# A change to a kernel

A Trainium2 kernel in raw Bass. Each change is traced through the code before it is run; then its result is given, and at the end why.

## The inputs

From the reference program:

~~~python
kernel_name = 'mk_xattn_ffn_d4_seqx_r8_1b00a1'
~~~

The reference program's inputs, by name, type and shape:

~~~text
x: float32 [32, 56, 128]
ctx_1024: float32 [32, 1500, 128]
mask_BxS2_ik0: int32 [32, 1500]
mask_BxS2_bk0: bool [32, 1500]
L0_xattn_Wq: float32 [128, 128]
L0_xattn_bq: float32 [128]
L0_xattn_Wk: float32 [128, 128]
L0_xattn_bk: float32 [128]
L0_ffn_gate_w: float32 [8, 128]
L0_ffn_gate_b: float32 [8]
L0_ffn_w1: float32 [8, 512, 128]
L0_ffn_b1: float32 [8, 512]
L0_ffn_w2: float32 [8, 128, 512]
L0_ffn_b2: float32 [8, 128]
L1_xattn_Wq: float32 [128, 128]
L1_xattn_bq: float32 [128]
L1_xattn_Wk: float32 [128, 128]
L1_xattn_bk: float32 [128]
L1_xattn_Wv: float32 [128, 128]
L1_xattn_bv: float32 [128]
L1_xattn_Wo: float32 [128, 128]
L1_xattn_bo: float32 [128]
L1_ffn_gate_w: float32 [128, 8]
L1_ffn_gate_b: float32 [8]
L1_ffn_w1: float32 [8, 128, 512]
L1_ffn_b1: float32 [8, 512]
L1_ffn_w2: float32 [8, 512, 128]
L1_ffn_b2: float32 [8, 128]
L2_xattn_w_q: float32 [128, 128]
L2_xattn_w_k: float32 [128, 128]
L2_xattn_w_v: float32 [128, 128]
L2_xattn_w_o: float32 [128, 128]
L2_ffn_w1: float32 [128, 512]
L2_ffn_b1: float32 [512]
L2_ffn_w2: float32 [512, 128]
L2_ffn_b2: float32 [128]
L3_xattn_ln_x_w: float32 [128]
L3_xattn_ln_x_b: float32 [128]
L3_xattn_ln_l_w: float32 [128]
L3_xattn_ln_l_b: float32 [128]
L3_xattn_Wq: float32 [128, 512]
L3_xattn_Wkv: float32 [128, 1024]
L3_xattn_q_scale: float32 [64]
L3_xattn_k_scale: float32 [64]
L3_xattn_Wo: float32 [512, 128]
L3_xattn_ln_o_w: float32 [128]
L3_xattn_ln_o_b: float32 [128]
L3_ffn_gate_w: float32 [2, 128]
L3_ffn_w1: float32 [2, 128, 512]
L3_ffn_b1: float32 [2, 512]
L3_ffn_w2: float32 [2, 512, 128]
L3_ffn_b2: float32 [2, 128]
L3_ffn_sw1: float32 [128, 512]
L3_ffn_sb1: float32 [512]
L3_ffn_sw2: float32 [512, 128]
L3_ffn_sb2: float32 [128]
~~~

## The kernel

This version passes the check below. Parts that the changes do not touch are left out, as marked.

~~~python
from contextlib import ExitStack
import concourse.bass as bass
from concourse import mybir
F32 = mybir.dt.float32
F32R = mybir.dt.float32r
I32 = mybir.dt.int32
ALU = mybir.AluOpType
ACT = mybir.ActivationFunctionType
AX = mybir.AxisListType
B, SQ, D = 32, 56, 128
SK = 1500
KT = 12
KP = SK // KT
TOK = B * SQ
NCH = 4
CH = TOK // NCH
NKC = 3
KC = SK // NKC
E, HID = 8, 512
HT = HID // D
TT = TOK // D
# ... lines 22 to 25 left out
HQ = H16 * SQ
RW = 2 * SQ
RT = HQ // RW
H8, DH = 8, 64
HQ3 = H8 * SQ
LN_EPS, L2_EPS = 1e-5, 1e-12
MAGIC = 12582912.0
MASKED = -1e9
# ... lines 34 to 40 stand in the diff
def one_ahead(eng, first, step, last):
    first(0, 0, 0)
    step(0, 0, 0)
    step(1, 1, 0)
    with eng.Fori(1, B // 2 - 1) as j:
        step(j * 2, 0, j)
        step(j * 2 + 1, 1, j)
    step(B - 2, 0, B // 2 - 1)
# ... lines 49 to 53 left out
def wait(eng, sem, value):
    if not isinstance(value, int) or value > 0:
        eng.wait_ge(sem, value)
def plain(eng, s):
    eng.wait_ge(s.x_loaded, 16)
def start_at_one(nc, sems):
    with nc.Block() as block:
        @block.sync
        def _(sp):
            for sem in sems:
                sp.sem_inc(sem, 1)
def clear(nc, sems):
    with nc.Block() as block:
        @block.gpsimd
        def _(pool):
            for sem in sems:
                pool.sem_clear(sem)
def batch_of(b):
    return bass.ds(b * SQ, SQ)
def setup(nc, s, a):
    zeroed, consts_made = s.zeroed, s.consts_made
    with nc.Block() as block:
        @block.sync
        def _(sp):
            sp.dma_start(s.x_T[:, :], a["x_T"]).then_inc(s.x_loaded, 16)
            sp.wait_ge(s.x_loaded, 16)
        @block.gpsimd
        def _(pool):
            nc.gpsimd.memset(s.ident[:, :], 0.0).then_inc(zeroed, 1)
            pool.wait_ge(zeroed, 1)
            nc.gpsimd.affine_select(out=s.ident[:, :], in_=s.ident[:, :], compare_op=ALU.not_equal, fill=1.0,
                                    base=0, pattern=[[-1, D]], channel_multiplier=1).then_inc(consts_made, 1)
        @block.vector
        def _(dve):
            nc.vector.memset(s.ones[:, :], 1.0).then_inc(consts_made, 1)
# ... lines 89 to 91 left out
def layer_norm(nc, s, name, src, dst, weight=None, bias=None, add_to=None, on_sync=None, on_pool=None,
# ... lines 93 to 97 left out
    tiles = [list(range(4 * c, min(4 * c + 4, TT))) for c in range(NCH)]
    def cols(t, c):
        return t[:, tiles[c][0] * D:(tiles[c][-1] + 1) * D]
    with ExitStack() as ctx:
# ... lines 102 to 133 left out
        def _(act):
            for c in range(NCH):
                act.wait_ge(s.centred, n0 + c + 1)
                nc.scalar.activation(cols(squares, c), cols(dst, c), ACT.Square).then_inc(s.squared, 1)
# ... lines 138 to 141 left out
            else:
                nc.scalar.activation(rstd[:, :], s.ps[:, NCH, 0:TT], ACT.Sqrt, bias=s.eps[:, 0:1]).then_inc(s.std_made, 1)
        @block.vector
        def _(dve):
            for c in range(NCH):
                dve.wait_ge(s.means_made, n0 + c + 1)
                nc.vector.tensor_tensor(cols(dst, c), cols(src, c), bank(c), ALU.subtract).then_inc(s.centred, 1)
# ... lines 149 to 195 left out
def attention_one_head(nc, s, a, norm):
# ... lines 197 to 199 left out
    with ExitStack() as ctx:
        def sb(name, shape, dt=F32):
            return ctx.enter_context(nc.sbuf_tensor(f"a0_{name}", shape, dt))
        sems = []
        def sem(name):
            sems.append(ctx.enter_context(nc.semaphore(f"a0_{name}")))
            return sems[-1]
# ... lines 207 to 216 left out
        weights_loaded, padded, q_made, q_taken, qk_made, qk_taken, qbk_made, qbk_taken = (
            sem(n) for n in ("weights_loaded", "padded", "q_made", "q_taken", "qk_made", "qk_taken", "qbk_made",
                             "qbk_taken"))
# ... lines 220 to 223 left out
        probs_turned, turned_taken, mixed, scaled, out_turned, added, stats_made = (
# ... lines 225 to 261 left out
        def _(pe):
# ... lines 263 to 301 left out
            def mix(j):
# ... lines 303 to 307 left out
                for t in range(KT):
                    if t % TG == 0:
                        pe.wait_ge(turned_taken, j * NKC + t // TG + 1)
                    for u in range(2):
                        mm = nc.tensor.matmul(s.ps[QP * u:QP * u + QP, 6, 0:D], probs_T[:, t, QP * u:QP * u + QP],
                                              ctx_N[(2 * j + u) % NB][:, t, :], start=(t == 0), stop=(t == KT - 1),
                                              skip_group_check=True)
                mm.then_inc(mixed, 1)
            def turn_out(j):
                pe.wait_ge(scaled, j + 1)
                if j:
                    pe.wait_ge(added, j)
                nc.tensor.transpose(s.ps[:, 7, 0:D], out[:, :], s.ident[:, :]).then_inc(out_turned, 1)
# ... lines 321 to 330 left out
        def _(act):
            for c in range(NCH):
                act.wait_ge(qk_made, c + 1)
                nc.scalar.activation(qk_pad[:, 8 * c:8 * c + 8, :].rearrange("d b q -> d (b q)"), s.ps[:, 4 + c, :],
                                     ACT.Copy).then_inc(qk_taken, 1)
            for j in range(PAIRS):
# ... lines 337 to 343 left out
                for k in range(NKC):
# ... lines 345 to 347 left out
                    nc.scalar.activation(probs_T[:, k * TG:(k + 1) * TG, :].rearrange("p t q -> p (t q)"),
                                         s.ps[0:KP, 3 + k, :], ACT.Copy).then_inc(turned_taken, 1)
        @block.vector
        def _(dve):
            dve.wait_ge(weights_loaded, 64)
# ... lines 353 to 387 left out
            def add(j):
                dve.wait_ge(out_turned, j + 1)
                cols = s.x_T[:, j * 2 * SQ:(j + 1) * 2 * SQ].rearrange("d (u q) -> d u q", u=2)
                nc.vector.tensor_tensor(cols, cols, s.ps[:, 7, 0:D].rearrange("d (u q) -> d u q", u=2)[:, :, 0:SQ],
                                        ALU.add).then_inc(added, 1)
# ... lines 393 to 404 left out
                if j:
                    add(j - 1)
                if j < PAIRS:
                    take_stats(2 * j)
        batches.close()
        clear(nc, sems)
def mixture(nc, s, a, layer, norm, top2):
# ... lines 412 to 418 stand in the diff
        def sb(name, shape, dt=F32):
            return ctx.enter_context(nc.sbuf_tensor(f"{layer}f_{name}", shape, dt))
        sems = []
        def sem(name):
            sems.append(ctx.enter_context(nc.semaphore(f"{layer}f_{name}")))
            return sems[-1]
        w12 = sb("w12", [D, E * WS])
        by_expert = w12[:, :].rearrange("p (e c) -> p e c", e=E)
        gate_w, gate_b = sb("gate_w", [D, E]), sb("gate_b", [D, E])
        b1, b2 = sb("b1", [D, E, HT]), sb("b2", [E, D])
# ... lines 429 to 437 stand in the diff
        tiles_of = sb("tiles_of", [E, D])
# ... lines 439 to 458 stand in the diff
                .then_inc(weights_loaded, 16)
# ... lines 460 to 484 stand in the diff
            return min(GROUP, TT - c * GROUP)
# ... lines 486 to 516 stand in the diff
                    g = k // GROUP
                    if k % GROUP == 0:
                        pe.wait_ge(slots_T_made, g + 1)
                    if k >= 3:
                        pe.wait_ge(hidden_taken, k - 2)
                    pe.wait_ge(weights_taken, k + 1)
                    for j in range(HT):
                        mm = nc.tensor.matmul(s.ps[:, 2 + k % 3, j * D:(j + 1) * D], weights[k % 3][:, j * D:(j + 1) * D],
                                              slots_T[:, k, :], start=True, stop=True, skip_group_check=True)
                    mm.then_inc(hidden_made, 1)
                def second_product(k):
                    g = k // GROUP
# ... lines 529 to 548 stand in the diff
                    mm = nc.tensor.matmul(s.ps[:, 7, t * E:(t + 1) * E], s.xn[:, t * D:(t + 1) * D], gate_w[:, :],
                                          start=True, stop=True, skip_group_check=True)
                mm.then_inc(logits_made, 1)
                for c in range(NCH):
                    for i in range(tokens(c)):
                        t = c * GROUP + i
                        mm = nc.tensor.transpose(s.ps[:, c, i * D:(i + 1) * D], s.xn[:, t * D:(t + 1) * D], s.ident[:, :])
# ... lines 556 to 567 stand in the diff
                                 skip_group_check=True).then_inc(counted, 1)
                pe.wait_ge(rounded, 2)
                nc.tensor.matmul(s.ps[:, 7, 256:256 + E], tiles_of[:, :], earlier[0:E, 0:E], start=True, stop=True,
                                 skip_group_check=True).then_inc(based, 1)
                nc.tensor.matmul(s.ps[0:E, 7, 384:385], earlier[0:E, 0:E], tiles_of[:, 0:1], start=True, stop=True,
                                 skip_group_check=True).then_inc(based, 1)
                pe.wait_ge(owned, 1)
                nc.tensor.matmul(s.ps[0:1, 7, 448:448 + NS], weights_at[:, :], owner[:, :], start=True, stop=True,
                                 skip_group_check=True).then_inc(offsets_made, 1)
                pe.wait_ge(weights_loaded, 32)
                pe.wait_ge(bias_blocks, 1)
                for n in range(E * HT):
                    e, j = n // HT, n % HT
                    mm = nc.tensor.matmul(s.ps[0:E, 6, 0:D], b1_blocks[:, e, j, :],
# ... lines 582 to 590 stand in the diff
                        first_product(k)
                    if k:
                        second_product(k - 1)
                    if k % GROUP == 0 and k // GROUP + 2 < NG:
                        turn_slots(k // GROUP + 2)
                for c in range(NCH):
                    for i in range(tokens(c)):
                        t = c * GROUP + i
# ... lines 599 to 616 stand in the diff
                for k in range(NS):
                    at = act.value_load(offset[0:1, k:k + 1], min_val=0, max_val=(E - 1) * WS)
                    if k >= 3:
                        act.wait_ge(tile_done, k - 2)
                    nc.scalar.activation(weights[k % 3][:, :], w12[:, bass.ds(at, W2)], ACT.Copy).then_inc(weights_taken, 1)
            @block.vector
            def _(dve):
                count = [0]
                def chain(ins):
# ... lines 626 to 638 stand in the diff
                dve.wait_ge(logits_made, 1)
                dve.wait_ge(gate_loaded, 64)
                chain(nc.vector.tensor_tensor(logits[:, :, :], s.ps[:, 7, 0:TT * E].rearrange("p (t e) -> p t e", e=E),
                                              bcast(gate_b[:, :], TT, 1), ALU.add))
                choose(logits, won)
                picks = won
                if top2:
                    nc.vector.tensor_tensor(best[:, :, :], logits[:, :, :], bcast(row_max[:, :], E, 2), ALU.subtract)\
                        .then_inc(exps_made, 1)
                    chain(nc.vector.scalar_tensor_tensor(logits[:, :, :], won[:, :, :], -1e38, logits[:, :, :],
                                                         ALU.mult, ALU.add))
                    dve.wait_ge(exps_made, 2)
                    choose(logits, second)
                    nc.vector.tensor_tensor(sel[:, :, :], won[:, :, :], second[:, :, :], ALU.add).then_inc(chosen, 1)
                else:
                    nc.vector.tensor_copy(sel[:, :, :], won[:, :, :]).then_inc(chosen, 1)
                dve.wait_ge(chosen, 1)
                nc.vector.tensor_reduce(sel_sum[:, :], sel[:, :, :].rearrange("p t e -> p e t"), AX.X, ALU.add)\
                    .then_inc(chosen, 1)
                if top2:
                    chain(nc.vector.tensor_tensor(eq[:, :, :], second[:, :, :], best[:, :, :], ALU.mult))
                    chain(nc.vector.tensor_reduce(share[:, 1, :], eq[:, :, :], AX.X, ALU.add))
                    chain(nc.vector.tensor_scalar(share[:, 0, :], share[:, 1, :], 1.0, None, ALU.add))
                    chain(nc.vector.reciprocal(share[:, 0, :], share[:, 0, :]))
                    chain(nc.vector.tensor_tensor(share[:, 1, :], share[:, 1, :], share[:, 0, :], ALU.mult))
                dve.wait_ge(counted, 2)
                nc.vector.tensor_scalar(tiles_of[:, :], s.ps[0:E, 5, 0:D], 1.0 / D, (D - 1.0) / (2 * D), ALU.mult, ALU.add)\
                    .then_inc(rounded, 1)
                dve.wait_ge(rounded, 1)
# ... lines 668 to 675 stand in the diff
                    chain(nc.vector.tensor_tensor(eq[:, :, :], picks[:, :, :], place[:, :, :], ALU.mult))
                    chain(nc.vector.tensor_reduce(slot[:, c, :], eq[:, :, :], AX.X, ALU.add))
                    nc.vector.tensor_copy(row_of[:, c, :], slot[:, c, :]).then_inc(rows_ready, 1)
                chain(nc.vector.tensor_copy(first[:, :], s.ps[0:E, 7, 384:385]))
                dve.wait_ge(rounded, 2)
                chain(nc.vector.tensor_tensor(last[:, :], first[:, :], tiles_of[:, 0:1], ALU.add))
                chain(nc.vector.tensor_scalar(begun[:, :], s.ps[0:E, 5, D:D + NS], first[:, 0:1], None, ALU.is_ge))
                chain(nc.vector.tensor_scalar(owner[:, :], s.ps[0:E, 5, D:D + NS], last[:, 0:1], None, ALU.is_ge))
                nc.vector.tensor_tensor(owner[:, :], begun[:, :], owner[:, :], ALU.subtract).then_inc(owned, 1)
                dve.wait_ge(offsets_made, 1)
                nc.vector.tensor_copy(offset[:, :], s.ps[0:1, 7, 448:448 + NS]).then_inc(offset_ready, 1)
                for e in range(E):
                    ins = nc.vector.tensor_copy(b1_blocks[:, e, :, e], b1[:, e, :])
                ins.then_inc(bias_blocks, 1)
# ... lines 690 to 695 stand in the diff
                                          s.ps[:, g % 2, 0:in_group(g) * D]).then_inc(slots_T_made, 1)
                def take_hidden(k):
                    dve.wait_ge(hidden_made, k + 1)
                    if k >= 2:
                        dve.wait_ge(tile_done, k - 1)
                    nc.vector.tensor_tensor(hidden[k % 2][:, :, :],
                                            s.ps[:, 2 + k % 3, :].rearrange("p (j q) -> p j q", j=HT),
                                            bcast(weights[k % 3][:, HID:W2], D, 2), ALU.max).then_inc(hidden_taken, 1)
                def take_y(g):
# ... lines 705 to 713 stand in the diff
                        take_slots(k // GROUP + 2)
                    if k >= GROUP + 1 and (k - GROUP - 1) % GROUP == 0:
                        take_y((k - GROUP - 1) // GROUP)
                done = (NS + 1 - GROUP - 1) // GROUP + 1
# ... lines 718 to 725 stand in the diff
                    nc.vector.scalar_tensor_tensor(back[0][:, t, :], back[1][:, t, :], share[:, 1, t:t + 1], back[0][:, t, :],
                                                   ALU.mult, ALU.add).then_inc(weighed, 1)
                for c in range(NCH):
                    cols = s.x_T[:, c * GROUP * D:(c * GROUP + tokens(c)) * D]
                    dve.wait_ge(back_turned, c + 1)
                    nc.vector.tensor_tensor(cols, cols, s.ps[:, c, 0:tokens(c) * D], ALU.add).then_inc(added, 1)
        clear(nc, sems)
def attention_16_heads(nc, s, a, layer, masked, biased, norm):
# ... lines 734 to 749 left out
    def of_batch(b, items):
        return [(kind, b + ahead, n) for kind, ahead, n in items if 0 <= b + ahead < B]
# ... lines 752 to 760 left out
    place = {item: k for k, item in enumerate(scratch)}
# ... lines 762 to 782 left out
    with ExitStack() as ctx:
        def sb(name, shape, dt=F32, on=ctx):
            return on.enter_context(nc.sbuf_tensor(f"{layer}a_{name}", shape, dt))
        sems = []
        def sem(name):
            sems.append(ctx.enter_context(nc.semaphore(f"{layer}a_{name}")))
            return sems[-1]
# ... lines 790 to 795 left out
        q_dram = nc.dram_tensor(f"{layer}_q", [3, D, TOK], F32, kind="Internal").ap()
        valid = s.xn
        if masked:
            neg_dram = nc.dram_tensor(f"{layer}_neg", [B, 2, SK], F32, kind="Internal").ap()
            valid_dram = nc.dram_tensor(f"{layer}_valid", [B, SK], F32, kind="Internal").ap()
# ... lines 801 to 817 left out
        ones_set, products, scratch_dve, scratch_act = (
            sem(n) for n in ("ones_set", "products", "scratch_dve", "scratch_act"))
        ctx_loaded, terms_loaded = [[sem(f"{what}_loaded{u}") for u in range(2)] for what in ("ctx", "terms")]
        valid_loaded, keys_moved = sem("valid_loaded"), sem("keys_moved")
        neg_moved = [sem(f"neg_moved{n}") for n in range(NKB)]
        k_hi_made, k_lo_made, queries_made, max_made, hi_split, row_moved, scores_made = (
            sem(n) for n in ("k_hi_made", "k_lo_made", "queries_made", "max_made", "hi_split", "row_moved", "scores_made"))
        probs_made, probs_used, acc_taken, normed = (
            sem(n) for n in ("probs_made", "probs_used", "acc_taken", "normed"))
        weights_loaded, mask_loaded, quads_loaded, zeroed, cut, prep, q_product, q_made, q_split = (
            sem(n) for n in ("weights_loaded", "mask_loaded", "quads_loaded", "zeroed", "cut", "prep", "q_product",
                             "q_made", "q_split"))
        q_hi_made = sem("q_hi_made")
        terms_stored, masks_made, masks_stored = (sem(n) for n in ("terms_stored", "masks_made", "masks_stored"))
        N_COLUMNS, N_QUADS = 3 if biased else 0, 8 if biased else 4
        ALL_WEIGHTS = 16 * (3 + N_COLUMNS)
        def load_first(sp):
            sp.dma_start(wq[:, :], a[f"{layer}_WqT"]).then_inc(weights_loaded, 16)
            sp.dma_start(wk[:, :], a[f"{layer}_WkT"]).then_inc(weights_loaded, 16)
            sp.dma_start(wv[:, :], a[f"{layer}_WvT"]).then_inc(weights_loaded, 16)
# ... lines 838 to 850 left out
        def set_first(pool):
# ... lines 852 to 858 left out
            nc.gpsimd.affine_select(out=head_mask[:, :], in_=head_mask[:, :], compare_op=ALU.is_ge, fill=0.0,
                                    base=0, pattern=[[-DK, H16]], channel_multiplier=1).then_inc(cut, 1)
            pool.wait_ge(cut, 1)
            nc.gpsimd.affine_select(out=head_mask[:, :], in_=head_mask[:, :], compare_op=ALU.is_ge, fill=0.0,
                                    base=DK - 1, pattern=[[DK, H16]], channel_multiplier=-1).then_inc(cut, 1)
# ... lines 864 to 876 left out
        def _(sp):
# ... lines 878 to 917 left out
            def store_terms(first, chunks):
                sp.wait_ge(q_split, first + chunks)
                cols = slice(first * CH, (first + chunks) * CH)
# ... lines 921 to 957 left out
        def _(pool):
            def take_keys_lo(b, n):
                cols = key_cols(n)
# ... lines 961 to 983 left out
        def _(pe):
            def keys_product(item):
                kind, b, n = item
# ... lines 987 to 994 left out
            def values_product(item):
                kind, b, n = item
# ... lines 997 to 1001 left out
            def score_rows(item):
                kind, b, n = item
# ... lines 1004 to 1014 left out
            def turn(item):
                kind, b, n = item
# ... lines 1017 to 1019 left out
            def spread_sums(item):
                kind, b, n = item
# ... lines 1022 to 1094 left out
        def _(act):
            def take_keys(item):
                kind, b, n = item
                cols = key_cols(n)
# ... lines 1099 to 1102 left out
            def take_values(item):
                kind, b, n = item
# ... lines 1105 to 1146 left out
        def _(dve):
            def empty_keys(item):
                kind, b, n = item
                cols = key_cols(n)
# ... lines 1151 to 1163 left out
            def empty_rows(item):
                kind, b, n = item
# ... lines 1166 to 1181 left out
            def split_maxima(item):
                kind, b, n = item
# ... lines 1184 to 1191 left out
            def norm(item):
                kind, b, n = item
# ... lines 1194 to 1216 left out
            for c in range(NCH):
                cols = slice(c * CH, (c + 1) * CH)
# ... lines 1219 to 1221 left out
            for c in range(NCH):
                cols = slice(c * CH, (c + 1) * CH)
# ... lines 1224 to 1248 left out
def output_projection(nc, s, name, heads_out, wo_quad, bv_quad, bias):
    with ExitStack() as ctx:
        biased, product_made, added = (ctx.enter_context(nc.semaphore(f"{name}_{n}"))
# ... lines 1252 to 1263 left out
        def _(pool):
            for c in range(NCH):
                cols = heads_out[:, :, c * CH:(c + 1) * CH]
# ... lines 1267 to 1275 left out
def quantized(nc, s, a, norm):
    with ExitStack() as ctx:
        def sb(name, shape, dt=F32):
            return ctx.enter_context(nc.sbuf_tensor(f"q2_{name}", shape, dt))
        def sem(name):
            return ctx.enter_context(nc.semaphore(f"q2_{name}"))
        w1, w2, b1, b2 = sb("w1", [D, HID]), sb("w2", [D, HT, D]), sb("b1", [D, HT]), sb("b2", [D, 1])
        quarter, minus_1024, half_cell = (sb(n, [D, 1]) for n in ("quarter", "minus_1024", "half_cell"))
        h, clamped, cell, over, y0, y1, hq = ([sb(f"{n}{u}", [D, HT, CH]) for u in range(2)]
                                        for n in ("h", "clamped", "cell", "over", "y0", "y1", "hq"))
        out = sb("out", [D, CH])
        weights, ready, hidden_made, scaled, cut, passed, ends, joined, out_made = (
# ... lines 1288 to 1405 left out
def routed(nc, s, a):
    NE = 3
    with ExitStack() as ctx:
        def sb(name, shape, dt=F32):
            return ctx.enter_context(nc.sbuf_tensor(f"r3_{name}", shape, dt))
        def sem(name):
            return ctx.enter_context(nc.semaphore(f"r3_{name}"))
# ... lines 1413 to 1415 left out
        second = sb("second", [D, CH])
# ... lines 1417 to 1422 left out
        ready, gates_made, second_taken, route, hidden_made, hidden_taken, out_made, out_taken = (
# ... lines 1424 to 1489 left out
def attention_latents(nc, s, a):
    with ExitStack() as ctx:
        def sb(name, shape, dt=F32):
            return ctx.enter_context(nc.sbuf_tensor(f"l3_{name}", shape, dt))
        def sem(name):
            return ctx.enter_context(nc.semaphore(f"l3_{name}"))
        NP = 4
# ... lines 1497 to 1509 left out
        loaded, columns_loaded, weights_loaded, others_loaded = (
# ... lines 1511 to 1516 left out
        with ExitStack() as sub:
            def tmp(name, shape, dt=F32):
                return sub.enter_context(nc.sbuf_tensor(f"l3_{name}", shape, dt))
# ... lines 1520 to 1526 left out
            (step, rows_made, squared, reduced, rooted, inverted, q_scaled, turned, q_taken, moved, ctx_std, rstd_made) = (
                sub.enter_context(nc.semaphore(f"l3q_{n}")) for n in
# ... lines 1529 to 1692 left out
        T = KT + 1
# ... lines 1694 to 1696 left out
        def space(name, shape, dt=F32):
            return loop_space.enter_context(nc.sbuf_tensor(f"l3_{name}", shape, dt))
# ... lines 1699 to 1704 left out
        norms = space("norms", [KP, T, H8])
# ... lines 1706 to 1708 left out
        S = [space(f"S{u}", [KP, T, HQ3]) for u in range(2)]
# ... lines 1710 to 1742 left out
        def _(pool):
# ... lines 1744 to 1750 left out
            def split_context(b, g):
                pool.wait_ge(xn_hi_made, b * NG + g + 1)
                cols = slice(g * 4 * KP, (g + 1) * 4 * KP)
# ... lines 1754 to 1784 left out
        def _(pe):
# ... lines 1786 to 1814 left out
            def queries_through_keys(b):
# ... lines 1816 to 1818 left out
                for j in range(NP):
                    mm = nc.tensor.matmul(s.ps[:, 4, j * 2 * SQ:(j + 1) * 2 * SQ], wkT[:, j, :],
                                          q_blocks[:, j, :, :].rearrange("p h q -> p (h q)"), start=True, stop=True,
                                          skip_group_check=True)
# ... lines 1823 to 1873 left out
            def value_product(b):
                pe.wait_ge(inv_sums, b + 1)
                for h in range(H8):
                    r = slice((h % 2) * DH, (h % 2 + 1) * DH)
                    cols = slice((NP + h // 2) * SQ, (NP + h // 2 + 1) * SQ)
# ... lines 1879 to 1928 left out
        def _(act):
# ... lines 1930 to 1937 left out
            def take_context(b):
                if b >= 2:
                    act.wait_ge(raw_made, (b - 1) * T)
                for g in range(NG):
                    cols = slice(g * 4 * KP, (g + 1) * 4 * KP)
# ... lines 1943 to 2004 left out
        def _(dve):
# ... lines 2006 to 2022 left out
            def scale_scores(b, i):
# ... lines 2024 to 2031 left out
                if t < KT:
                    ins = nc.vector.scalar_tensor_tensor(*heads_of, neg_cols[:, b, t:t + 1], factors, ALU.add, ALU.mult)
                else:
                    ins = nc.vector.tensor_tensor(*heads_of, factors, ALU.mult)
# ... lines 2036 to 2051 left out
            def maxima(b):
# ... lines 2053 to 2058 left out
                nc.vector.tensor_tensor(diag[:, :, :], bcast(s.ident[0:2 * SQ, 0:2 * SQ], NP, 1),
                                        bcast(neg_max[:, :], 2 * SQ, 2), ALU.mult).then_inc(diag_made, 1)
# ... lines 2061 to 2066 left out
            def mix(b):
                dve.wait_ge(weighed, b + 1)
# ... lines 2069 to 2083 left out
            def take_output(b):
                dve.wait_ge(y_made, b + 1)
                nc.vector.tensor_scalar(latents[:, b * SQ:(b + 1) * SQ], s.ps[:, 4, 0:SQ], out_bias[:, 0:1], None, ALU.add)\
                    .then_inc(y_taken, 1)
            nc.vector.memset(norms[:, :, :], 1.0).then_inc(init, 1)
# ... lines 2089 to 2126 left out
        layer_norm(nc, s, "l3o", latents, s.xn, affine[:, 4:5], affine[:, 5:6], add_to=s.x_T)
def build(nc, a, out_T):
    with ExitStack() as ctx:
        def sb(name, shape, dt=F32):
            return ctx.enter_context(nc.sbuf_tensor(name, shape, dt))
        def sem(name):
            return ctx.enter_context(nc.semaphore(name))
        s = Shared()
        s.ps = ctx.enter_context(nc.psum_tensor("ps", [D, 8, 512], F32))
        s.x_T, s.xn, s.ident, s.ones = sb("x_T", [D, TOK]), sb("xn", [D, TOK]), sb("ident", [D, D]), sb("ones", [D, D])
        s.average, s.eps, s.eps_squared = sb("average", [D, D]), sb("eps", [D, 1]), sb("eps_squared", [D, 1])
        s.ctx_stats = sb("ctx_stats", [KP, B, KT, 6])
        s.means_made, s.centred, s.squared, s.vars_made, s.std_made, s.inverted, s.spread_made, s.scaled = (
            sem(n) for n in ("means_made", "centred", "squared", "vars_made", "std_made", "inverted", "spread_made",
                             "scaled"))
# ... lines 2142 to 2148 stand in the diff
            normalized(phase)
            stage(nc, s, a, *args)
        setup(nc, s, a)
        attention_one_head(nc, s, a, lambda: normalized(0))
        mixture(nc, s, a, "L0", lambda **beside: normalized(1, **beside), False)
        attention_16_heads(nc, s, a, "L1", True, True, lambda **beside: normalized(2, **beside))
        mixture(nc, s, a, "L1", lambda **beside: normalized(3, **beside), True)
# ... lines 2156 to 2159 left out
        with nc.Block() as block:
            @block.sync
            def _(sp):
                sp.dma_start(out_T, s.x_T[:, :]).then_inc(stored, 16)
                sp.wait_ge(stored, 16)
def _layouts(i, np):
# ... lines 2166 to 2168 left out
    a = {"x_T": i["x"].reshape(TOK, D).T, "ctx_N": i["ctx_1024"], "ctx_T": by_tile(i["ctx_1024"]),
# ... lines 2170 to 2224 left out
~~~

## The check

Each version is built for the chip and then run in the instruction-level simulator with its race detector on. The run must end, and the outputs must be finite and agree with the reference within bounds. A version can fail by a data race, a semaphore race, a deadlock, NaN or inf, wrong values, a read of memory that it has not written, or a refusal by the build. The simulator fills memory that was never written with NaN and refuses most reads of bytes that still belong to an earlier tile.

## Change 1, to the kernel above

~~~diff
--- before.py
+++ after.py
@@ -34,7 +34,7 @@
 MASKED_PARTS = (-999817216.0, -182784.0)
 NEVER = -1e30
 class Shared:
-    norms = scaled_steps = products = loads = moves = 0
+    norms = scaled_steps = products = loads = scatters = returns = 0
 def bcast(ap, n, at):
     shape = list(ap.shape)
     return ap.unsqueeze(at).broadcast_to(shape[:at] + [n] + shape[at:])
@@ -412,7 +412,7 @@
     WS, W2 = 2 * HID + HT, HID + HT
     CHOICES = 2 if top2 else 1
     NS = TT * CHOICES + E - 1
-    GROUP = 4
+    GROUP, PAD = 4, 8
     NG = (NS + GROUP - 1) // GROUP
     LOADS = [range(n, min(n + 2 * GROUP, NS)) for n in range(0, NS, 2 * GROUP)]
     with ExitStack() as ctx:
@@ -429,9 +429,11 @@
         b1_blocks = sb("b1_blocks", [D, E, HT, E])
         expert_bias = sb("expert_bias", [E, D])
         rank, earlier = sb("rank", [D, E]), sb("earlier", [D, D])
-        zero_row = sb("zero_row", [D, D])
+        empty_row = sb("empty_row", [D, D + 1])
         logits, best, eq, won, second, sel, place = (sb(n, [D, TT, E]) for n in
                                                      ("logits", "best", "eq", "won", "second", "sel", "place"))
+        weight_of, weight_T = sb("weight_of", [D, TT, E]), sb("weight_T", [E, TOK])
+        counts = [sb(f"counts{n}", [D, PAD + TT, E]) for n in range(2)]
         row_max, row_rank = sb("row_max", [D, TT]), sb("row_rank", [D, TT])
         sel_sum = sb("sel_sum", [D, E])
         share, slot, row_of = (sb(n, [D, 2, TT], dt) for n, dt in (("share", F32), ("slot", F32), ("row_of", I32)))
@@ -439,20 +441,21 @@
         first, last, weights_at = (sb(n, [E, 1]) for n in ("first", "last", "weights_at"))
         begun, owner = sb("begun", [E, NS]), sb("owner", [E, NS])
         offset = sb("offset", [1, NS], I32)
-        x_rows = sb("x_rows", [D, TT, D])
-        slots, slots_T, y_rows = sb("slots", [D, NS, D]), sb("slots_T", [D, NS, D]), sb("y_rows", [D, NS, D])
+        x_rows = sb("x_rows", [D, CHOICES, TT, D + 1])
+        slots, slots_T, y_rows = sb("slots", [D, NS, D + 1]), sb("slots_T", [D, NS, D]), sb("y_rows", [D, NS, D])
+        row_to = sb("row_to", [D, NS], I32)
         weights = [sb(f"weights{n}", [D, W2]) for n in range(3)]
         hidden = [sb(f"hidden{n}", [D, HT, D]) for n in range(2)]
         back = [sb(f"back{c}", [D, TT, D]) for c in range(CHOICES)]
-        slots_dram = nc.dram_tensor(f"{layer}_slots", [NS * D, D], F32, kind="Internal").ap()
-        y_dram = nc.dram_tensor(f"{layer}_y", [NS * D, D], F32, kind="Internal").ap()
-        gate_loaded, weights_loaded, const_made, emptied = (
-            sem(n) for n in ("gate_loaded", "weights_loaded", "const_made", "emptied"))
+        slots_dram = nc.dram_tensor(f"{layer}_slots", [NS * D, D + 1], F32, kind="Internal").ap()
+        y_dram = nc.dram_tensor(f"{layer}_y", [CHOICES * TOK + D, D], F32, kind="Internal").ap()
+        gate_loaded, weights_loaded, const_made, emptied, rows_numbered = (
+            sem(n) for n in ("gate_loaded", "weights_loaded", "const_made", "emptied", "rows_numbered"))
         def load_first(sp):
             sp.dma_start(gate_w[:, :], a[f"{layer}_gate_w"]).then_inc(gate_loaded, 16)
             sp.dma_start(gate_b[:, :], a[f"{layer}_gate_b"].broadcast_to([D, E])).then_inc(gate_loaded, 16)
-            sp.wait_ge(const_made, 2)
-            sp.dma_start(slots_dram.rearrange("(k p) d -> p k d", p=D), bcast(zero_row[:, :], NS, 1)).then_inc(emptied, 16)
+            sp.wait_ge(rows_numbered, 2)
+            sp.dma_start(slots_dram.rearrange("(k p) d -> p k d", p=D), bcast(empty_row[:, :], NS, 1)).then_inc(emptied, 16)
             sp.dma_start(b1[:, :, :].rearrange("p e j -> p (e j)"), a[f"{layer}_b1"]).then_inc(gate_loaded, 16)
             sp.dma_start(b2[:, :], a[f"{layer}_b2"]).then_inc(gate_loaded, 16)
             sp.dma_start(by_expert[:, :, 0:HID], a[f"{layer}_w1"].rearrange("p (e c) -> p e c", e=E))\
@@ -460,25 +463,35 @@
             sp.dma_start(by_expert[:, :, W2:WS], a[f"{layer}_w2"].rearrange("p (e c) -> p e c", e=E))\
                 .then_inc(weights_loaded, 16)
         def set_first(pool):
-            nc.gpsimd.memset(zero_row[:, :], 0.0).then_inc(const_made, 1)
+            nc.gpsimd.memset(empty_row[:, 0:D], 0.0).then_inc(rows_numbered, 1)
+            nc.gpsimd.iota(empty_row[:, D:D + 1], [[0, 1]], base=CHOICES * TOK, channel_multiplier=1,
+                           allow_small_or_imprecise_dtypes=True).then_inc(rows_numbered, 1)
             nc.gpsimd.memset(earlier[:, :], 1.0).then_inc(const_made, 1)
-            pool.wait_ge(const_made, 2)
+            for n in range(2):
+                nc.gpsimd.memset(counts[n][:, 0:PAD, :], 0.0).then_inc(const_made, 1)
+            pool.wait_ge(const_made, 3)
             nc.gpsimd.affine_select(out=earlier[:, :], in_=earlier[:, :], compare_op=ALU.is_ge, fill=0.0, base=-1,
                                     pattern=[[1, D]], channel_multiplier=-1).then_inc(const_made, 1)
             nc.gpsimd.memset(b1_blocks[:, :, :, :], 0.0).then_inc(const_made, 1)
             for e in range(E):
                 nc.gpsimd.memset(rank[:, e:e + 1], float(E - e)).then_inc(const_made, 1)
+            for c in range(CHOICES):
+                nc.gpsimd.iota(x_rows[:, c, :, D:D + 1], [[D, TT], [0, 1]], base=c * TOK, channel_multiplier=1,
+                               allow_small_or_imprecise_dtypes=True).then_inc(rows_numbered, 1)
         norm(on_sync=load_first, on_pool=set_first)
         (logits_made, rows_turned, x_rows_made, bias_blocks, bias_made, exps_made, step, chosen, ranked, counted, rounded,
          based, owned, offsets_made, offset_ready, rows_ready, slots_loaded, slots_turned, slots_T_made,
-         weights_taken, hidden_made, hidden_taken, tile_done, y_taken, y_stored, weighed, back_turned, added) = (
+         weights_taken, hidden_made, hidden_taken, tile_done, y_taken, rows_read, weights_ready, weights_turned, weight_T_made,
+         biases_made, back_loaded, weighed, back_turned, added) = (
             sem(n) for n in (
                 "logits_made", "rows_turned", "x_rows_made", "bias_blocks", "bias_made", "exps_made", "step", "chosen",
                 "ranked", "counted", "rounded", "based", "owned", "offsets_made", "offset_ready", "rows_ready",
                 "slots_loaded", "slots_turned", "slots_T_made", "weights_taken", "hidden_made", "hidden_taken", "tile_done",
-                "y_taken", "y_stored", "weighed", "back_turned", "added"))
-        s.moves += TT * CHOICES
-        all_moved = 16 * s.moves
+                "y_taken", "rows_read", "weights_ready", "weights_turned", "weight_T_made", "biases_made", "back_loaded",
+                "weighed", "back_turned", "added"))
+        s.scatters += TT * CHOICES
+        s.returns += NS
+        all_scattered, all_returned = 16 * s.scatters, 16 * s.returns
         def in_group(g):
             return min(GROUP, NS - g * GROUP)
         def tokens(c):
@@ -486,31 +499,37 @@
         with nc.Block() as block:
             @block.sync
             def _(sp):
-                sp.wait_ge(s.scattered, all_moved)
+                sp.wait_ge(s.scattered, all_scattered)
                 for n, tiles in enumerate(LOADS):
                     sp.dma_start(slots[:, tiles[0]:tiles[-1] + 1, :],
                                  slots_dram[tiles[0] * D:(tiles[-1] + 1) * D].rearrange("(k p) d -> p k d", p=D))\
                         .then_inc(slots_loaded, 16)
                     sp.wait_ge(slots_loaded, 16 * n + 16)
-                for tiles in LOADS:
-                    sp.wait_ge(y_taken, (tiles[-1] + GROUP) // GROUP)
-                    sp.dma_start(y_dram[tiles[0] * D:(tiles[-1] + 1) * D].rearrange("(k p) d -> p k d", p=D),
-                                 y_rows[:, tiles[0]:tiles[-1] + 1, :]).then_inc(y_stored, 16)
+                sp.wait_ge(s.returned, all_returned)
+                for g in range(NCH):
+                    for c in range(CHOICES):
+                        first = c * TOK + g * GROUP * D
+                        sp.dma_start(back[c][:, g * GROUP:g * GROUP + tokens(g), :],
+                                     y_dram[first:first + tokens(g) * D].rearrange("(t p) d -> p t d", p=D))\
+                            .then_inc(back_loaded, 16)
+                    sp.wait_ge(back_loaded, 16 * CHOICES * (g + 1))
             @block.gpsimd
             def _(pool):
                 pool.wait_ge(emptied, 16)
-                pool.wait_ge(x_rows_made, NCH)
+                pool.wait_ge(rows_numbered, 2 + CHOICES)
+                pool.wait_ge(x_rows_made, NCH * CHOICES)
                 pool.wait_ge(rows_ready, CHOICES)
                 for t in range(TT):
                     for c in range(CHOICES):
                         nc.gpsimd.indirect_dma_start(slots_dram, bass.IndirectOffsetOnAxis(row_of[:, c, t:t + 1], 0),
-                                                     x_rows[:, t, :], None).then_inc(s.scattered, 16)
-                pool.wait_ge(y_stored, 16 * len(LOADS))
-                for t in range(TT):
-                    for c in range(CHOICES):
-                        nc.gpsimd.indirect_dma_start(back[c][:, t, :], None, y_dram,
-                                                     bass.IndirectOffsetOnAxis(row_of[:, c, t:t + 1], 0))\
-                            .then_inc(s.gathered, 16)
+                                                     x_rows[:, c, t, :], None).then_inc(s.scattered, 16)
+                for n, tiles in enumerate(LOADS):
+                    pool.wait_ge(rows_read, n + 1)
+                    for k in tiles:
+                        if k % GROUP == 0:
+                            pool.wait_ge(y_taken, k // GROUP + 1)
+                        nc.gpsimd.indirect_dma_start(y_dram, bass.IndirectOffsetOnAxis(row_to[:, k:k + 1], 0),
+                                                     y_rows[:, k, :], None).then_inc(s.returned, 16)
             @block.tensor
             def _(pe):
                 def first_product(k):
@@ -529,20 +548,19 @@
                     if k % GROUP == 0 and g >= 2:
                         pe.wait_ge(y_taken, g - 1)
                     out = s.ps[:, 5 + g % 2, k % GROUP * D:(k % GROUP + 1) * D]
-                    nc.tensor.matmul(out, owner[:, k:k + 1].broadcast_to([E, D]), expert_bias[:, :], start=True, stop=False,
-                                     skip_group_check=True)
                     at = pe.value_load(offset[0:1, k:k + 1], min_val=0, max_val=(E - 1) * WS)
                     pe.wait_ge(hidden_taken, k + 1)
                     for j in range(HT):
                         mm = nc.tensor.matmul(out, hidden[k % 2][:, j, :], w12[:, bass.ds(at + W2 + j * D, D)],
-                                              start=False, stop=(j == HT - 1), skip_group_check=True)
+                                              start=(j == 0), stop=(j == HT - 1), skip_group_check=True)
                     mm.then_inc(tile_done, 1)
                 def turn_slots(g):
                     pe.wait_ge(slots_loaded, 16 * (g // 2) + 16)
                     if g >= 2:
                         pe.wait_ge(slots_T_made, g - 1)
                     for i in range(in_group(g)):
-                        mm = nc.tensor.transpose(s.ps[:, g % 2, i * D:(i + 1) * D], slots[:, g * GROUP + i, :], s.ident[:, :])
+                        mm = nc.tensor.transpose(s.ps[:, g % 2, i * D:(i + 1) * D], slots[:, g * GROUP + i, 0:D],
+                                                 s.ident[:, :])
                     mm.then_inc(slots_turned, 1)
                 pe.wait_ge(gate_loaded, 64)
                 for t in range(TT):
@@ -556,12 +574,9 @@
                     mm.then_inc(rows_turned, 1)
                 pe.wait_ge(chosen, 1)
                 nc.tensor.matmul(s.ps[:, 4, 0:TT * E], earlier[:, :], sel[:, :, :].rearrange("p t e -> p (t e)"), start=True,
-                                 stop=False, skip_group_check=True)
-                for n in range(1, TT):
-                    mm = nc.tensor.matmul(s.ps[:, 4, n * E:TT * E], s.ones[:, :],
-                                          sel[:, 0:TT - n, :].rearrange("p t e -> p (t e)"), start=False,
-                                          stop=(n == TT - 1), skip_group_check=True)
-                mm.then_inc(ranked, 1)
+                                 stop=True, skip_group_check=True)
+                nc.tensor.matmul(s.ps[:, 4, TT * E:2 * TT * E], s.ones[:, :], sel[:, :, :].rearrange("p t e -> p (t e)"),
+                                 start=True, stop=True, skip_group_check=True).then_inc(ranked, 1)
                 pe.wait_ge(chosen, 2)
                 nc.tensor.matmul(s.ps[0:E, 5, 0:D], sel_sum[:, :], s.ones[:, :], start=True, stop=True).then_inc(counted, 1)
                 nc.tensor.matmul(s.ps[0:E, 5, D:D + NS], s.ones[:, 0:E], earlier[:, 0:NS], start=True, stop=True,
@@ -582,9 +597,22 @@
                                           w12[:, e * WS + W2 + j * D:e * WS + W2 + (j + 1) * D], start=(n == 0),
                                           stop=(n == E * HT - 1))
                 mm.then_inc(bias_made, 1)
+                pe.wait_ge(weights_ready, 1)
+                pe.wait_ge(x_rows_made, NCH * CHOICES)
+                for c in range(NCH):
+                    for i in range(tokens(c)):
+                        t = c * GROUP + i
+                        mm = nc.tensor.transpose(s.ps[0:E, c, i * D:(i + 1) * D], weight_of[:, t, :], s.ident[:, :])
+                    mm.then_inc(weights_turned, 1)
+                pe.wait_ge(bias_blocks, 3)
+                for c in range(NCH):
+                    pe.wait_ge(weight_T_made, c + 1)
+                    nc.tensor.matmul(s.ps[:, c, 0:tokens(c) * D], expert_bias[:, :],
+                                     weight_T[:, c * GROUP * D:(c * GROUP + tokens(c)) * D], start=True, stop=True)\
+                        .then_inc(biases_made, 1)
+                pe.wait_ge(added, NCH)
                 for g in range(2):
                     turn_slots(g)
-                pe.wait_ge(bias_blocks, 3)
                 pe.wait_ge(offset_ready, 1)
                 for k in range(NS + 1):
                     if k < NS:
@@ -599,18 +627,23 @@
                         if top2:
                             pe.wait_ge(weighed, 2 * t + 2)
                         elif i == 0:
-                            pe.wait_ge(s.gathered, all_moved)
+                            pe.wait_ge(back_loaded, 16 * (c + 1))
                         mm = nc.tensor.transpose(s.ps[:, c, i * D:(i + 1) * D], back[0][:, t, :], s.ident[:, :])
                     mm.then_inc(back_turned, 1)
             @block.scalar
             def _(act):
-                for c in range(NCH):
-                    act.wait_ge(rows_turned, c + 1)
-                    nc.scalar.activation(x_rows[:, c * GROUP:c * GROUP + tokens(c), :].rearrange("p t d -> p (t d)"),
-                                         s.ps[:, c, 0:tokens(c) * D], ACT.Copy).then_inc(x_rows_made, 1)
+                def take_rows(c, g):
+                    act.wait_ge(rows_turned, g + 1)
+                    nc.scalar.activation(x_rows[:, c, g * GROUP:g * GROUP + tokens(g), 0:D],
+                                         s.ps[:, g, 0:tokens(g) * D].rearrange("p (t d) -> p t d", d=D), ACT.Copy)\
+                        .then_inc(x_rows_made, 1)
+                for g in range(NCH):
+                    take_rows(0, g)
                 if top2:
                     act.wait_ge(exps_made, 1)
                     nc.scalar.activation(best[:, :, :], best[:, :, :], ACT.Exp).then_inc(exps_made, 1)
+                    for g in range(NCH):
+                        take_rows(1, g)
                 act.wait_ge(weights_loaded, 32)
                 act.wait_ge(bias_blocks, 2)
                 act.wait_ge(offset_ready, 1)
@@ -626,13 +659,22 @@
                     count[0] += 1
                     ins.then_inc(step, 1)
                     dve.wait_ge(step, count[0])
+                def earlier_tiles():
+                    here, there = counts
+                    chain(nc.vector.tensor_copy(here[:, PAD:PAD + TT, :].rearrange("p t e -> p (t e)"),
+                                                s.ps[:, 4, TT * E:2 * TT * E]))
+                    for n in (1, 2, 4, 8):
+                        chain(nc.vector.tensor_tensor(there[:, PAD:PAD + TT, :], here[:, PAD:PAD + TT, :],
+                                                      here[:, PAD - n:PAD + TT - n, :], ALU.add))
+                        here, there = there, here
+                    return here
                 def choose(values, picked):
                     chain(nc.vector.tensor_reduce(row_max[:, :], values[:, :, :], AX.X, ALU.max))
                     chain(nc.vector.tensor_tensor(eq[:, :, :], values[:, :, :], bcast(row_max[:, :], E, 2), ALU.is_equal))
                     chain(nc.vector.tensor_tensor(eq[:, :, :], eq[:, :, :], bcast(rank[:, :], TT, 1), ALU.mult))
                     chain(nc.vector.tensor_reduce(row_rank[:, :], eq[:, :, :], AX.X, ALU.max))
                     chain(nc.vector.tensor_tensor(picked[:, :, :], eq[:, :, :], bcast(row_rank[:, :], E, 2), ALU.is_equal))
-                dve.wait_ge(const_made, 4 + E)
+                dve.wait_ge(const_made, 5 + E)
                 chain(nc.vector.tensor_reduce(weights_at[:, :], earlier[0:E, 0:E], AX.X, ALU.add))
                 chain(nc.vector.tensor_scalar(weights_at[:, :], weights_at[:, :], -float(WS), float((E - 1) * WS), ALU.mult,
                                               ALU.add))
@@ -668,8 +710,10 @@
                 nc.vector.tensor_scalar(tiles_of[:, :], tiles_of[:, :], MAGIC, MAGIC, ALU.add, ALU.subtract)\
                     .then_inc(rounded, 1)
                 dve.wait_ge(ranked, 1)
+                before = earlier_tiles()
+                chain(nc.vector.tensor_tensor(place[:, :, :], s.ps[:, 4, 0:TT * E].rearrange("p (t e) -> p t e", e=E),
+                                              before[:, PAD - 1:PAD + TT - 1, :], ALU.add))
                 dve.wait_ge(based, 2)
-                chain(nc.vector.tensor_copy(place[:, :, :].rearrange("p t e -> p (t e)"), s.ps[:, 4, 0:TT * E]))
                 chain(nc.vector.scalar_tensor_tensor(place[:, :, :], bcast(s.ps[:, 7, 256:256 + E], TT, 1), float(D),
                                                      place[:, :, :], ALU.mult, ALU.add))
                 for c, picks in enumerate((won, second)[:CHOICES]):
@@ -690,6 +734,21 @@
                 nc.vector.tensor_scalar(by_expert[:, :, HID:W2], b1[:, :, :], -1.0, None, ALU.mult).then_inc(bias_blocks, 1)
                 dve.wait_ge(bias_made, 1)
                 nc.vector.tensor_tensor(expert_bias[:, :], s.ps[0:E, 6, 0:D], b2[:, :], ALU.add).then_inc(bias_blocks, 1)
+                if top2:
+                    chain(nc.vector.tensor_tensor(weight_of[:, :, :], second[:, :, :], bcast(share[:, 1, :], E, 2), ALU.mult))
+                    chain(nc.vector.tensor_tensor(eq[:, :, :], won[:, :, :], bcast(share[:, 0, :], E, 2), ALU.mult))
+                    nc.vector.tensor_tensor(weight_of[:, :, :], weight_of[:, :, :], eq[:, :, :], ALU.add)\
+                        .then_inc(weights_ready, 1)
+                else:
+                    nc.vector.tensor_copy(weight_of[:, :, :], won[:, :, :]).then_inc(weights_ready, 1)
+                for c in range(NCH):
+                    dve.wait_ge(weights_turned, c + 1)
+                    nc.vector.tensor_copy(weight_T[:, c * GROUP * D:(c * GROUP + tokens(c)) * D],
+                                          s.ps[0:E, c, 0:tokens(c) * D]).then_inc(weight_T_made, 1)
+                for c in range(NCH):
+                    cols = s.x_T[:, c * GROUP * D:(c * GROUP + tokens(c)) * D]
+                    dve.wait_ge(biases_made, c + 1)
+                    nc.vector.tensor_tensor(cols, cols, s.ps[:, c, 0:tokens(c) * D], ALU.add).then_inc(added, 1)
                 def take_slots(g):
                     dve.wait_ge(slots_turned, g + 1)
                     nc.vector.tensor_copy(slots_T[:, g * GROUP:g * GROUP + in_group(g), :].rearrange("p k d -> p (k d)"),
@@ -705,9 +764,17 @@
                     dve.wait_ge(tile_done, g * GROUP + in_group(g))
                     nc.vector.tensor_copy(y_rows[:, g * GROUP:g * GROUP + in_group(g), :].rearrange("p k d -> p (k d)"),
                                           s.ps[:, 5 + g % 2, 0:in_group(g) * D]).then_inc(y_taken, 1)
+                def number_rows(n):
+                    tiles = LOADS[n]
+                    dve.wait_ge(slots_loaded, 16 * n + 16)
+                    nc.vector.tensor_copy(row_to[:, tiles[0]:tiles[-1] + 1], slots[:, tiles[0]:tiles[-1] + 1, D])\
+                        .then_inc(rows_read, 1)
+                number_rows(0)
                 for g in range(2):
                     take_slots(g)
                 for k in range(NS + 2):
+                    if k % (2 * GROUP) == GROUP and k // (2 * GROUP) + 1 < len(LOADS):
+                        number_rows(k // (2 * GROUP) + 1)
                     if k < NS:
                         take_hidden(k)
                     if k % GROUP == 2 and k // GROUP + 2 < NG:
@@ -718,8 +785,8 @@
                 for g in range(done, NG):
                     take_y(g)
                 for t in range(TT if top2 else 0):
-                    if t == 0:
-                        dve.wait_ge(s.gathered, all_moved)
+                    if t % GROUP == 0:
+                        dve.wait_ge(back_loaded, 16 * CHOICES * (t // GROUP + 1))
                     nc.vector.tensor_scalar(back[0][:, t, :], back[0][:, t, :], share[:, 0, t:t + 1], None, ALU.mult)\
                         .then_inc(weighed, 1)
                     dve.wait_ge(weighed, 2 * t + 1)
@@ -2142,7 +2209,7 @@
         s.product_made, s.product_taken, s.loaded, s.x_loaded, s.zeroed, s.consts_made = (
             sem(n) for n in ("product_made", "product_taken", "loaded", "x_loaded", "zeroed", "consts_made"))
         stored = sem("stored")
-        s.scattered, s.gathered = sem("scattered"), sem("gathered")
+        s.scattered, s.returned = sem("scattered"), sem("returned")
         def normalized(phase, **beside):
             layer_norm(nc, s, f"norm{phase}", s.x_T, s.xn, **beside)
         def run(phase, stage, *args):
~~~

### Trace

1. Hunks in order.
- `Shared`: `moves` becomes `scatters` and `returns`. `PAD = 8` is new.
- `zero_row` becomes `empty_row` [D, D+1]. New buffers: `weight_of`, `weight_T`, `counts`, `row_to`.
- `x_rows` gains a choice dimension and a 129th column; `slots` and `slots_dram` rows become 129 wide; `y_dram` becomes `[CHOICES * TOK + D, D]`.
- `load_first` waits on `rows_numbered`. `set_first` gains pad memsets and iotas.
- SP: the y stores go; loads of `back` come after `s.returned`. Pool: the gathers become scatters of `y_rows` through `row_to`.
- PE: the bias matmul leaves `second_product`; ranks use two matmuls in bank 4; weight transposes and bias products use banks 0-3.
- ACT: `take_rows` fills one or two copies. DVE: `earlier_tiles`, `weight_of`, `weight_T`, adds into `x_T`, `number_rows`, waits on `back_loaded`.
- `build`: `s.gathered` becomes `s.returned`.

2. Sizes. TT = 14 and `tokens` = 4, 4, 4, 2. L0: NS = 21, NG = 6, LOADS of 8, 8, 5. L1: NS = 35, NG = 9, five LOADS. In L1 the largest buffers are w12 32896 B, slots 18060, slots_T and y_rows 17920 each, x_rows 14448, back 14336, weights 7680, weight_T 7168 and hidden 4096. With the small tiles and the printed shared buffers this is near 170 KB per partition. Some layer-norm scratch is left out, but some 40 KB remain under about 208 KiB.

3. `set_first`. `const_made` receives `earlier` 1 and `counts` 2, then `pool.wait_ge(const_made, 3)`, then affine_select 1, b1_blocks 1 and rank 8: 13 in all. DVE waits for `5 + E` = 13. `rows_numbered` receives two for `empty_row` and later one per choice. Can SP's wait for 2 be met by a later iota? All increments come from one engine. The Trainium skill's GPSIMD reference says each core goes to instruction N+1 only after its share of N, and completion needs all eight, so the first two increments are the `empty_row` pair. The memset and iota write different columns.

4. Row numbers. `empty_row[:, D]` = CHOICES·1792 + p, highest 3584 + 127 = 3711 in L1, the last row of `y_dram` (3712 rows). `x_rows[p, c, t, D]` = c·1792 + 128t + p. All are exact in fp32. The iota patterns `[[D, TT], [0, 1]]` and `[[0, 1]]` match [128,14,1] and [128,1].

5. `x_rows` scatter. ACT fills columns 0:D, incrementing `x_rows_made` 4 or 8 times. Pool waits for `2 + CHOICES` on `rows_numbered`, `NCH * CHOICES`, `emptied` and `rows_ready`. Both halves of a 129-element row are therefore written, and the empty fill is ordered before the scatters. `s.scattered` reaches 16·14 after L0 and 16·42 after L1, matching `all_scattered`.

6. Ranks. Bank 4 columns 0:112 and 112:224 come from two `start=True` matmuls. The second start clears bits, not data, so the first result stays. `ranked` is on the second; MATMULs complete in order. `earlier_tiles`: `here` = counts[0] gets per-tile totals, and steps 1, 2, 4, 8 read back to PAD-8 = 0. After four swaps it is an inclusive prefix over up to 16 tiles. `before[:, PAD-1:PAD+13]` is the exclusive prefix, with zero at t = 0. Pads of both buffers are zeroed and never written. Each step is chained, and only one operand of the `place` add is PSUM. Values equal the old ones-matmul sum.

7. Does first_product overwrite bank 4 early? At k = 2 it writes bank 4; PE has waited for `offset_ready`, which DVE raises after `place`. It cannot.

8. Bias path. `weight_of` is built from `won`, `second` and `share` with chained steps, then `weights_ready`. PE waits also for `x_rows_made`, so ACT has finished with banks 0-3. Transposes of [128,8] go to `s.ps[0:E, c, ...]`; DVE copies them to `weight_T`; PE waits `weight_T_made, c + 1` before overwriting bank c. The matmul has K = 8, M = 128, N = 512 or 256. DVE adds after `biases_made`, PE waits `added, NCH` before `turn_slots(0)` uses bank 0. No engine pair meets in a bank. The sum of share × expert_bias equals the old bias in each y.

9. Cycle? DVE reaches `weights_ready` after `bias_made`; PE raises that before waiting for `weights_ready`. PE's wait for `bias_blocks` 3 comes after DVE's `expert_bias`. ACT's second `take_rows` needs only `rows_turned` and `exps_made`, both raised earlier. DVE's adds depend on PE matmuls already issued. The circle does not form.

10. `second_product`: the removed owner matmul carried the start flag; `start=(j == 0)` takes it over. Its clear hits finished columns' bits only. The `y_taken` wait before it stays.

11. `number_rows`: n = 0 before the loop, then k = 4, 12 for L0 (k = 20 fails `3 < 3`) and 4, 12, 20, 28 for L1: all LOADS. Each waits `16 * n + 16`, and SP serialises its loads. Pool waits `rows_read, n + 1` and, at each group start, `y_taken, k // GROUP + 1`. L0 last: k = 20 wants 6; `done` = 17//4+1 = 5 and `take_y(5)` follows, making 6. SP's slot loads need nothing from DVE after `rows_ready`, so progress holds. Casting strided fp32 to int32 is a plain SBUF copy.

12. Scatter to `y_dram`. Within one DMA, real rows are unique and dump rows differ by p, so no index repeats, as the DMA rules ask. Across DMAs, empty slots of different k at the same p name the same dump row, unordered: L0 has 21·128 − 1792 = 896 empty slots over 128 dump rows, so overlap occurs. Can it matter? SP reads only `first:first + tokens(g) * D`, at most CHOICES·TOK, so dump bytes are never read. Whether the race detector compares actual scattered rows for these writes on Pool's one queue is not shown. The passing code leaves its scatters into `slots_dram` unordered among themselves, but their real rows were disjoint, so that does not settle it. This is the chief exposure.

13. Return. `s.returned` totals 16·21, then 16·56; SP waits for the full total before reading. Every token and choice has one slot, so every read row was written. SP's local `first` shadows the tile only inside `_(sp)`. `back_loaded` waits are 16·(c+1) for PE in L0 and 32·(t//4+1) for DVE in L1; SP waits each group out before the next, so no later DMA fills a count.

14. `x_T` is added to twice. The second add follows `back_turned`, which follows PE's `added, NCH` wait, so the first is complete. Final transposes use banks whose slot and hidden reads are already waited for.

15. Weighing. Counts, banks and sums agree. The riskiest access is the repeated dump row of step 12, for which a race report is possible; `first + tokens(g) * D` keeps those bytes out of any result. The forecast is a pass, with a data race the main alternative.

Verdict before the run: it passes the check (chance of passing: 76 in 100).

### Result

The version failed with a data race.

~~~text
RaceCondition: Single-core race (core 0)
WRITE(L0_y) without proper synchronization with prior op WRITE(L0_y) that updates returned to 32, but this WRITE only waited on returned >= 0. Both are SDMA packets (numbered per (queue, engine) ring, over the whole run, in the order their producers registered them): prior is packet #15 on SWDGE queue 0 (qPoolDynamic) engine 11; current is packet #17 on SWDGE queue 0 (qPoolDynamic) engine 11: same ring (engine 11), but no packet from #15 up to (not including) #17 carries DMB or WB, and a bit on the later packet itself orders nothing before it. Remedy: DMB or WB on the earlier packet (or one be [cut]
Prior Instruction I-2624 :  PL DMACopy out=[dt.float32@L0_y_set:[[128, 1920], [1, 128]]] in=[dt.float32@L0f_y_rows_set+128:[[2688, 128], [1, 128]], dt.int32@L0f_row_to_set+1:[[21, 128], [1, 1]], R[Pool_last_index_2622]] queue=qPoolDynamic mode=Copy oob_is_err=True cce_op=AluOpType.bypass single_packet=False ant_dge_precooked=False  update:S[returned]+=16
Current Instruction I-2630 :  PL DMACopy out=[dt.float32@L0_y_set:[[128, 1920], [1, 128]]] in=[dt.float32@L0f_y_rows_set+384:[[2688, 128], [1, 128]], dt.int32@L0f_row_to_set+3:[[21, 128], [1, 1]], R[Pool_last_index_2628]] queue=qPoolDynamic mode=Copy oob_is_err=True cce_op=AluOpType.bypass single_packet=False ant_dge_precooked=False  update:S[returned]+=16
~~~

## Trying a fix

Step 12 found it. In L0, `y_rows` offsets 128 and 384 make prior #15 k = 1 (`returned` 32) and current #17 k = 3; its wait is 0. Only the Remedy text is cut. Waiting for all earlier scatters before each, in both layers, supplies order without more dump rows.

~~~diff
--- before.py
+++ after.py
@@ -529,4 +529,5 @@
                         if k % GROUP == 0:
                             pool.wait_ge(y_taken, k // GROUP + 1)
+                        wait(pool, s.returned, all_returned - 16 * (NS - k))
                         nc.gpsimd.indirect_dma_start(y_dram, bass.IndirectOffsetOnAxis(row_to[:, k:k + 1], 0),
                                                      y_rows[:, k, :], None).then_inc(s.returned, 16)
~~~

Before scatter k the wait wants the earlier layer's total plus 16·k, so every previous write has landed. L0 starts at 0, which `wait` skips; L1 starts at 336 and ends at 896. Pool waits only for DMAs it has already issued, so no cycle arises and no buffer grows. The remaining risk is a later fault, in the reloads or in L1, that this race hid; a pass is the likelier outcome. Chance of passing: 86 in 100.

The patched version passed the check.

The run confirms that ordering the `y_dram` scatters removes the race and that no second fault shows; the patched version was not run on a chip. It adds more order than needed: scatters that share no row now wait too. Dump rows numbered apart for each tile would need no such wait; that would take a larger `y_dram`. "ends at 896" is not the last wait: that is 336 + 16·34 = 880, and 896 is SP's total.

## Why change 1 failed

The deciding rule, from the Trainium skill's DMA page, is that a later write on the same ring is not ordered after an earlier one; the completion semaphore supplies that order. Before the change, SP stored disjoint tiles into `y_dram` and Pool only gathered from it, so no row was written twice. After it, every empty slot at partition p names row `CHOICES * TOK + p`, so two tiles with an empty slot there write one row.

On a chip the fault looks harmless (not run): SP reads only `first:first + tokens(g) * D`, below `CHOICES * TOK`, so whichever dump write lands last is never read.

The trace in hindsight. Step 12 reached the spot, then left open "Whether the race detector compares actual scattered rows", and step 15 weighed the race as only possible.

The printed code answers half of that. The passing kernel's scatters into `slots_dram` also run with no wait between them and are given the whole tensor as output, so a check that compared whole outputs would have refused them. They do not tell a check by written rows from one that takes a queue's writes as ordered, so step 12 was right that they do not settle it. The ring rule does: it leaves two writes of one row unordered even on Pool's one queue, and step 12 had already counted such rows, so step 15 should have forecast the race. "dump bytes are never read" excuses the result, not a write-write race.

Step 2's weights figure is wrong too: three tiles of W2 = 516 floats take 6192 B, not 7680. The other listed buffer sizes recount correctly, and the space verdict stands. The trace named no second fault, and the patched version showed none.

To carry over. When several DMA writes have no wait ordering them, even on one queue, count whether any row repeats across them, padding rows sent to a common dump area included: a repeat is a write-write race even when nothing reads those rows.
